# A change to a kernel

A Trainium2 kernel in raw Bass. Each change is traced through the code before it is run; then its result is given, and at the end why.

## The inputs

From the reference program:

~~~python
kernel_name = 'mk_gnn_ffn_d2_gnn_r8_2bf898'
~~~

The reference program's inputs, by name, type and shape:

~~~text
x: float32 [6250, 256]
src: int32 [106250]
dst: int32 [106250]
edge_attr_3: float32 [106250, 3]
L0_gnn_W: float32 [256, 256]
L0_gnn_a_src: float32 [8, 32]
L0_gnn_a_dst: float32 [8, 32]
L0_gnn_edge_W: float32 [256, 3]
L0_gnn_edge_b: float32 [256]
L0_gnn_bias: float32 [256]
L0_ffn_W_fx: float32 [256, 512]
L0_ffn_b_fx: float32 [512]
L0_ffn_W_x: float32 [256, 512]
L0_ffn_b_x: float32 [512]
L0_ffn_W_slice: float32 [64, 64]
L0_ffn_b_slice: float32 [64]
L0_ffn_W_q: float32 [64, 64]
L0_ffn_W_k: float32 [64, 64]
L0_ffn_W_v: float32 [64, 64]
L0_ffn_W_out: float32 [512, 256]
L0_ffn_b_out: float32 [256]
L0_ffn_temperature: float32 [1, 8, 1, 1]
L1_gnn_W_u: float32 [8, 256]
L1_gnn_b_u: float32 [8]
L1_gnn_W_v: float32 [8, 256]
L1_ffn_Wr: float32 [256, 8]
L1_ffn_br: float32 [8]
L1_ffn_ln_g: float32 [8, 256]
L1_ffn_ln_b: float32 [8, 256]
L1_ffn_W1: float32 [8, 256, 1024]
L1_ffn_b1: float32 [8, 1024]
L1_ffn_W2: float32 [8, 1024, 256]
L1_ffn_b2: float32 [8, 256]
~~~

## The kernel

This version passes the check below. Parts that the changes do not touch are left out, as marked.

~~~python
import numpy as np
import concourse.bass as bass
from concourse import mybir
from contextlib import ExitStack
F32 = mybir.dt.float32
BF16 = mybir.dt.bfloat16
I32 = mybir.dt.int32
ALU = mybir.AluOpType
ACT = mybir.ActivationFunctionType
AX = mybir.AxisListType.X
N = 6250
E = 106250
# ... lines 13 to 22 left out
C = 4
# ... lines 24 to 44 left out
    def link(self, ins, wait=True):
# ... lines 46 to 49 left out
    def wait(self, n=None):
# ... lines 51 to 107 left out
def sort_nodes(nc, K, ins, dr):
    with ExitStack() as stack:
        m = Mem(nc, stack)
        J, R, RB, W, GT, PG, B = 2, 10, 5, 10, 10, 5, 2
# ... lines 112 to 133 left out
        drow = m.sb("p_drow", [P, R, EJ], I32)
# ... lines 135 to 183 left out
        idx_ok = m.sem("p_idx_ok"); landed = [m.sem(f"p_landed{r}") for r in range(R)]; used = m.sem("p_used")
# ... lines 185 to 196 left out
        with nc.Block() as block:
# ... lines 198 to 232 left out
            def _(pool):
# ... lines 234 to 264 left out
                for t in range(NT):
                    if t % GT == 0:
                        pool.wait_ge(idx_ok, t // GT + 1)
                    if t >= R:
                        pool.wait_ge(used, t - R + 1)
                    pool.indirect_dma_start(out=drow[:, t % R, :], out_offset=None, in_=dview,
                                            in_offset=bass.IndirectOffsetOnAxis(ap=blk_i[:, t:t + 1], axis=0)
                                            ).then_inc(landed[t % R], 16)
# ... lines 273 to 275 left out
            def _(dve):
# ... lines 277 to 283 left out
                def count(t):
                    dve.wait_ge(landed[t % R], 16 * (t // R) + 16)
                    return v.tensor_scalar(drow[:, t % R, :], drow[:, t % R, :], node[:, t:t + 1], 0.0, ALU.is_lt, ALU.add, accum_out=cnt[:, t:t + 1]).then_inc(used, 1)
# ... lines 287 to 305 left out
                for t in range(R):
# ... lines 307 to 316 left out
                for t in range(R, NT):
# ... lines 318 to 389 left out
            def _(act):
# ... lines 391 to 414 left out
                def group(u, first, last_group):
                    for r in range(W):
# ... lines 417 to 419 left out
                        if r > 0:
                            rows(u, r - 1, first and r - 1 < RB)
# ... lines 422 to 425 left out
            def _(pe):
# ... lines 427 to 452 left out
                def group(u, first, last_group):
                    for r in range(W):
                        if r < W - 1 or not last_group:
                            turn(W * u + (r + 1), (r + 1) % 2)
                        product(W * u + r, r % 2, first and r < 2)
# ... lines 458 to 492 left out
def windows(nc, K, dr, m, dall):
    T = lambda n: m.sem("x_" + n)
    GT = 7
# ... lines 496 to 619 left out
def graph(nc, K, ins, dr, layer):
# ... lines 621 to 625 left out
    with ExitStack() as stack:
# ... lines 627 to 631 left out
        R = 4
        recs = m.sb(L + "recs", [Q, R, REC])
        rows = m.sb(L + "rows", [Q, R, C, RW])
        msg = m.sb(L + "msg", [Q, 2, C, MW])
        al = m.sb(L + "al", [Q, 2, (C + 1) * H])
        dd = m.sb(L + "dd", [Q, 2, (C + 1) * H])
        cs = m.sb(L + "cs", [Q, 2, H])
        accs = m.sb(L + "accs", [Q, MW])
        den = m.sb(L + "den", [Q, H])
        if not vscale:
            accf = m.sb(L + "accf", [Q, MW])
        pA = m.ps(L + "pA", [Q, 2, 512])
        pp = m.ps(L + "pp", [Q, 512])
        if first_layer:
            LW = HD + 2
            ew = m.sb(L + "ew", [128, C, D])
            prod = m.sb(L + "prod", [Q, 2, C * H, LW])
            recT = m.sb(L + "recT", [128, 2, Q])
            pE = m.ps(L + "pE", [Q, 2, C * D])
            pRT = m.ps(L + "pRT", [REC, 512])
        else:
            sdst = K["sdst"]
            fin = m.sb(L + "fin", [Q, D])
        S = lambda n: m.sem(L + n)
        rec_in = [S(f"rec_in{r}") for r in range(R)]; rows_in = [S(f"rows_in{r}") for r in range(R)]
        rows_ok = S("rows_ok"); w_in = S("w_in"); w_zero = S("w_zero"); pace = S("pace"); cch = S("cch"); fch = S("fch")
        recT_ps = S("recT_ps"); recT_ok = S("recT_ok"); enc_ok = S("enc_ok"); enc_free = S("enc_free"); lane_ok = S("lane_ok")
        dd_ok = S("dd_ok"); pp_ok = S("pp_ok"); cs_ok = S("cs_ok"); msg_ok = S("msg_ok"); acc_ok = S("acc_ok"); agg_ok = S("agg_ok"); x_ok = S("x_ok")
        row_of = lambda ap: ap.rearrange("p a h -> p (a h)")
        by_head = lambda ap: ap.rearrange("p (h w) -> p h w" if first_layer else "p (w h) -> p h w", h=H)
        by_chunk_head = lambda ap: ap.rearrange("p a c (h w) -> p (a c) h w" if first_layer else "p a c (w h) -> p (a c) h w", h=H)
        def bounds(eng, t):
            return (eng.value_load(K["ct"][0:1, bass.ds(t, 1)], min_val=0, max_val=CMAX - 2 * WIN),
                    eng.value_load(K["lt"][0:1, bass.ds(t, 1)], min_val=2, max_val=CMAX - WIN))
        def by_tile(eng, body, end):
            def tile(t, lo, last):
                body(t, lo, True, False, False)
                with eng.Fori(lo + 1, last) as i:
                    body(t, i, False, False, False)
                body(t, last, False, True, isinstance(t, int) and t == QT - 1)
                return last
            tile(0, 0, bounds(eng, 0)[1])
            with eng.Fori(1, QT - 1) as t:
                tile(t, *bounds(eng, t))
            end(tile(QT - 1, *bounds(eng, QT - 1)))
        with nc.Block() as block:
            @block.sync
            def _(sp):
                n2 = groups(sp, K)
                if first_layer:
                    sp.wait_ge(w_zero, 2)
                    for j in range(C):
                        sp.dma_start(ew[4 * j + 1:4 * j + 4, j, :], ins["L0_gnn_edge_WT"]).then_inc(w_in, 16)
                        sp.dma_start(ew[REC:REC + 1, j, :], ins["L0_gnn_edge_b"].unsqueeze(0)).then_inc(w_in, 16)
                def load(u, r):
                    sp.dma_start(recs[:, r, :], dr["slots"][:, bass.ds(4 * u + r, 1), :].rearrange("q a c -> q (a c)").bitcast(F32)).then_inc(rec_in[r], 16)
                def relay(u, r):
                    sp.wait_ge(rows_in[r], 16 * C * (u + 1))
                    sp.sem_inc(rows_ok, 1)
                for r in range(R):
                    load(0, r)
                with sp.Fori(0, n2 + (2 if first_layer else 1)) as u:
                    for r in range(R):
                        relay(u, r)
                        if first_layer:
                            sp.wait_ge(recT_ps, 4 * u + (r + 1))
                            sp.sem_inc(pace, 1)
                        load(u + 1, r)
                if first_layer:
                    for r in range(R):
                        sp.wait_ge(rec_in[r], 16 * (n2 + 3))
                        sp.sem_inc(pace, 1)
                else:
                    for r in range(R):
                        relay(n2 + 1, r)
            @block.gpsimd
            def _(pool):
                n2 = groups(pool, K)
                def gather(u, first):
                    for r in range(R):
                        pool.wait_ge(rec_in[r], 16 * u + 16)
                        pool.sem_inc(pace, 1)
                        if not first:
# ... lines 715 to 720 stand in the diff
                gather(0, True)
                with pool.Fori(1, n2 + 2) as u:
                    gather(u, False)
            @block.tensor
            def _(pe):
                t_ = nc.tensor
                n2 = groups(pe, K)
                def transpose(u, r):
                    first = isinstance(u, int) and u == 0 and r == 0
                    u, r = u + r // R, r % R
                    pe.wait_ge(rec_in[r], 16 * u + 16)
                    if not first:
                        pe.sem_inc(pace, 1)
                        pe.wait_ge(recT_ok, 4 * u + r)
                    t_.transpose(pRT[:, 0:Q], recs[:, r, :], K["ident"][:]).then_inc(recT_ps, 1)
                def encode(i, b, early):
                    pe.wait_ge(recT_ok, i + 1)
                    if not early:
                        pe.sem_inc(pace, 1)
                        pe.wait_ge(enc_free, i - 1)
                    for c in range(0, C * D, 512):
                        last = t_.matmul(pE[:, b, c:c + 512], recT[:, b, :], ew[:].rearrange("p c d -> p (c d)")[:, c:c + 512], start=True, stop=True)
                    last.then_inc(enc_ok, 1)
                def aggregate(i, b):
                    pe.wait_ge(msg_ok, i + 1)
                    pe.sem_inc(pace, 1)
                    for j in range(C):
                        t_.matmul(pA[:, b, 0:MW], K["ident"][:], msg[:, b, j, :], start=(j == 0), stop=False)
                    pe.wait_ge(acc_ok, i + 1)
                    t_.matmul(pA[:, b, 0:MW], K["ident"][:], accs[:], start=False, stop=True).then_inc(agg_ok, 1)
                def group(u, first):
                    for r in range(R):
                        i = 4 * u + r
                        if first_layer:
                            encode(i + 2, r % 2, False)
                            transpose(u, r + 3)
                        if not (first and r == 0):
                            aggregate(i - 1, (r - 1) % 2)
                pe.wait_ge(w_zero, 3)
                t_.matmul(pA[:, 1, 0:MW], K["ident"][:], accs[:], start=True, stop=True).then_inc(agg_ok, 1)
                if first_layer:
                    pe.wait_ge(w_in, 32 * C)
                    transpose(0, 0)
                    transpose(0, 1)
                    encode(0, 0, True)
                    transpose(0, 2)
                    encode(1, 1, True)
                peeled(pe, n2 + 2, group)
                aggregate(4 * n2 + 7, 1)
            @block.scalar
            def _(act):
                s = nc.scalar
                def record(i, b):
                    act.wait_ge(recT_ps, i + 1)
                    act.sem_inc(pace, 1)
                    s.activation(row_of(recT[0:REC, b, :]) if not isinstance(b, int) else recT[0:REC, b, :], pRT[:, 0:Q], ACT.Copy).then_inc(recT_ok, 1)
                def lanes(t, i):
                    act.wait_ge(rows_ok, i + 1)
                    act.sem_inc(pace, 1)
                    to = prod[:, bass.ds(i % 2, 1), :, :].rearrange("p a (c h) w -> p (a c) h w", h=H)
                    s.activation(to[:, :, :, HD], rows[:, bass.ds(i % R, 1), :, D:D + H].rearrange("p a c w -> p (a c) w"), ACT.Copy)
                    s.activation(to[:, :, :, HD + 1], over(row_of(dall[:, bass.ds(t, 1), D + H:RW]), 1, C), ACT.Copy).then_inc(lane_ok, 1)
                def body(t, i, opens, closes, ends):
                    b2 = bass.ds(i % 2, 1)
                    if first_layer and not ends:
                        lanes(t + 1 if closes else t, i + 1)
                    act.wait_ge(dd_ok, i + 1)
                    act.sem_inc(pace, 1)
                    if vscale and not (isinstance(i, int) and i == 0):
                        act.wait_ge(agg_ok, i)
                        act.sem_inc(pace, 1)
                    d_ = row_of(dd[:, b2, :])
                    s.activation(by_chunk_head(msg[:, b2, :, :])[:, :, :, HD], d_[:, 0:C * H].rearrange("p (c h) -> p c h", h=H), ACT.Exp)
                    if vscale and opens:
                        s.activation(row_of(cs[:, b2, :]), d_[:, 0:H], ACT.Copy, scale=0.0)
                    elif vscale:
                        s.activation(row_of(cs[:, b2, :]), d_[:, C * H:], ACT.Exp)
                    s.activation(pp[:, 0:C * H], d_[:, 0:C * H], ACT.Exp).then_inc(pp_ok, 1)
                    if first_layer:
                        record(i + 3, bass.ds((i + 1) % 2, 1))
# ... lines 801 to 824 left out
            def _(dve):
# ... lines 826 to 841 left out
                def messages(i):
                    b2, b4 = bass.ds(i % 2, 1), bass.ds(i % R, 1)
# ... lines 844 to 867 left out
                def body(t, i, opens, closes, ends):
# ... lines 869 to 880 left out
                    else:
                        dve.wait_ge(rows_ok, i + 1)
                        dve.sem_inc(pace, 1)
                        ch.link(v.tensor_tensor(heads(sc), rows[:, bass.ds(i % R, 1), :, D:D + H].rearrange("p a c w -> p (a c) w"),
# ... lines 885 to 924 left out
def slice_ffn(nc, K, ins, dr):
    with ExitStack() as stack:
# ... lines 927 to 1006 left out
        with ExitStack() as s2:
            m2 = Mem(nc, s2)
            T = lambda n: m2.sem("f1_" + n)
            XB, W = 6, 6
# ... lines 1011 to 1023 left out
            with nc.Block() as block:
                @block.tensor
                def _(pe):
# ... lines 1027 to 1043 left out
                    def group(u, first, last_group):
                        for r in range(W + 1 if last_group else W):
# ... lines 1046 to 1052 left out
                            for k in range(4):
                                t_.matmul(pTok[k][:, 0:D + 1], sw[0:q, r % 2, k * 128:(k + 1) * 128], xn[0:q, r % XB, :],
                                          start=first and r == 0, stop=ends, skip_group_check=True)
                            if not (first and r == 0):
# ... lines 1057 to 1067 left out
                def _(act):
# ... lines 1069 to 1087 left out
                    def group(u, first, last_group):
                        for r in range(W + 1 if last_group else W):
                            if r + 3 <= W or not last_group:
                                turned(u, r + 3)
                            if r + 4 <= W or not last_group:
                                normed(u, r + 4, first and r + 4 < XB)
                            if not (first and r == 0):
# ... lines 1095 to 1106 left out
                def _(dve):
# ... lines 1108 to 1131 left out
                    def group(u, first, last_group):
                        for r in range(W + 1 if last_group else W):
                            if r + 1 <= W or not last_group:
                                front(u, r + 1, first and r + 1 < 2)
                            back(u, r, first and r < 2)
# ... lines 1137 to 1248 left out
        with ExitStack() as s2:
# ... lines 1250 to 1254 left out
            RB, PB, GT, LAG = 8, 4, 7, 10
# ... lines 1256 to 1365 left out
def experts(nc, K, ins, dr, out):
    with ExitStack() as stack:
# ... lines 1368 to 1379 left out
        with ExitStack() as s2:
# ... lines 1381 to 1386 left out
            GT = 7
# ... lines 1388 to 1416 left out
            B = 4
# ... lines 1418 to 1435 left out
            with nc.Block() as block:
# ... lines 1437 to 1454 left out
                def _(pe):
# ... lines 1456 to 1470 left out
                    def group(u, first, last_group):
                        for b in range(3 if last_group else 2):
                            if b < 2 or not last_group:
                                turn(2 * u + (b + 1), (b + 1) % 2)
                            product(2 * u + b, b % 2, first)
# ... lines 1476 to 1491 left out
                def _(act):
# ... lines 1493 to 1507 left out
                    def group(u, first, last_group):
                        for b in range(3 if last_group else 2):
                            if b < 2 or not last_group:
                                normed(2 * u + (b + 1), (b + 1) % 2)
                            turned(2 * u + b, b % 2, first)
# ... lines 1513 to 1626 left out
        with ExitStack() as s2:
# ... lines 1628 to 1656 left out
            with nc.Block() as block:
                @block.sync
                def _(sp):
# ... lines 1660 to 1665 left out
                    def step(u, first):
# ... lines 1667 to 1672 left out
                def _(pool):
# ... lines 1674 to 1686 left out
                    def add(u, first, left):
                        for b in range(2):
# ... lines 1689 to 1693 left out
                            if not (first and b == 0):
# ... lines 1695 to 1709 left out
                def _(pe):
# ... lines 1711 to 1745 left out
                    def group(u, first, last_group):
# ... lines 1747 to 1758 left out
                def _(act):
# ... lines 1760 to 1781 left out
                    def group(u, first, last_group):
# ... lines 1783 to 1793 left out
                def _(dve):
# ... lines 1795 to 1809 left out
                    def group(u, first, last_group):
                        for b in range(2):
# ... lines 1812 to 1814 left out
                            if not first:
# ... lines 1816 to 1878 left out
~~~

## The check

Each version is built for the chip and then run in the instruction-level simulator with its race detector on. The run must end, and the outputs must be finite and agree with the reference within bounds. A version can fail by a data race, a semaphore race, a deadlock, NaN or inf, wrong values, a read of memory that it has not written, or a refusal by the build. The simulator fills memory that was never written with NaN and refuses most reads of bytes that still belong to an earlier tile. The race detector takes semaphore waits and drains, with what follows from them, as order. Queue order serves between TensorE's matmuls and transposes, except in the row-tile case below; on another engine it does not order a compute instruction's write after an earlier compute instruction's read, whatever the distance. It also counts as data races, when nothing orders them, two engines on one PSUM bank and 32-partition quadrant, reads included; two matmuls from different row tiles of one tiling mode into one bank and quadrant; and two Pool instructions in which different Q7 cores both read or both write the same 16 partitions, the cores being counted from each operand's start partition. A wait on an engine's compute instruction covers its earlier compute instructions. Most reads of SBUF or PSUM bytes last written under another tensor's name are refused, padding included.

## Change 1, to the kernel above

~~~diff
--- before.py
+++ after.py
@@ -715,6 +715,10 @@
                             pool.wait_ge(msg_ok, 4 * (u - 1) + (r + 1))
                             pool.sem_inc(pace, 1)
                         for j in range(C):
+                            if j == 1 and not (first and r == 0):
+                                pr, pu = (r - 1) % R, (u if r > 0 else u - 1)
+                                pool.wait_ge(rows_in[pr], 16 * C * (pu + 1))
+                                pool.sem_inc(pace, 1)
                             pool.indirect_dma_start(out=rows[:, r, j, :], out_offset=None, in_=rows_d,
                                                     in_offset=bass.IndirectOffsetOnAxis(ap=recs[:, r, 4 * j:4 * j + 1].bitcast(I32), axis=0)
                                                     ).then_inc(rows_in[r], 16)
~~~

### Trace

1. The diff has one hunk, in `gather(u, first)` of the Pool block in `graph`. Inside `for j in range(C)`, at `j == 1` and except on the first record of the first group, it adds a wait on `rows_in[pr]` and an increment of `pace`. `pr` is the previous ring slot of R = 4, and `pu` is the group in which that slot was last gathered. No buffer, bank, shape, DMA operand or DMA increment is altered.

2. Indices by hand, with C = 4, so each slot and group adds 4 × 16 = 64 to its semaphore.
 - `gather(0, True)`: r = 0 is skipped. At r = 1, 2, 3 the waits are `rows_in[0]`, `rows_in[1]`, `rows_in[2]` >= 64.
 - u = 1, r = 0: pr = (−1) % 4 = 3, pu = 0, so `rows_in[3]` >= 64. At r = 1: `rows_in[0]` >= 128.
 - u = 10, r = 0: `rows_in[3]` >= 640. At r = 2: `rows_in[1]` >= 704.
 - Last trip, u = n2 + 1: r = 0 gives `rows_in[3]` >= 64(n2 + 1), and r = 3 gives `rows_in[2]` >= 64(n2 + 2).

3. Can any of these values be unreachable? Slot pr received four DMAs in each group from 0 to pu, each ending in `.then_inc(rows_in[r], 16)`, so the total issued is 64(pu + 1). All were issued by Pool earlier in program order than the new wait: at u = 1, r = 0 the `rows_in[3]` DMAs are those of `gather(0, True)`. The count equals the threshold exactly on the first, middle and last trips.

4. Does the wait form a cycle with another engine? The awaited DMAs are already issued; the Trainium skill, in the DMA page, states that DMA engines do not wait on semaphores, and any wait happens on the issuing sequencer beforehand. Their index words in `recs` had landed under `pool.wait_ge(rec_in[r], 16 * u + 16)`. They therefore finish without help from SP, PE, ACT or DVE.
 The engines that wait on the delayed gathers, through `relay`, need slot r's remaining three DMAs. Those follow a wait that always ends. Slot r's `msg_ok` wait stands before the j loop and concerns an older record, 4(u − 1) + r, whose rows were fully issued long before. No cycle appears.

5. Could the threshold be met by the wrong increments? The DMA page warns that two in-flight DMAs sharing one semaphore make an intermediate count ambiguous. Four chunks share `rows_in[pr]`, but the threshold is the full sum of everything issued on it. The next increment of `rows_in[pr]` comes from Pool itself, one or more slots later in its program, after this wait has passed. For pr = 3 waited at u = 1, r = 0, the next gather into slot 3 is u = 1, r = 3. No later increment can stand in.

6. `relay` on SP waits on the same semaphore with `16 * C * (u + 1)`. Is that pair still ordered against slot reuse? Reuse stays behind `pool.wait_ge(msg_ok, 4 * (u - 1) + (r + 1))`, and `messages` follows rows reported through `rows_ok`, which `relay` increments only after its wait; the full DVE chain is partly left out. The hunk removes none of it. A second reader of a semaphore does not consume the count.

7. Is the extra `pool.sem_inc(pace, 1)` harmful? SP, PE, ACT, DVE and Pool all increment `pace` already, without mutual order, in this same wait-then-increment form. No printed line waits on `pace`. An exact count on it would have to sit in the left-out lines, which cannot be judged. It is a plain addition on the engine's own sequencer and touches no tile.

8. Operand legality: `pu + 1` with the `Fori` variable is the same kind of expression as `4 * (u - 1) + (r + 1)` in the wait above. With u the Python integer 0 it is constant, and only r > 0 reaches it, so no negative group occurs. `pr` is always a Python integer, so the list index is valid.

9. Memory order: the j = 0 DMA still follows the `rec_in` and `msg_ok` waits, and j = 1..3 follow one more. Reload of `recs[:, r, :]` stays behind `relay(u, r)`, which needs all four chunks of slot r, so the index words cannot be replaced while Pool is held between j = 0 and j = 1. Both layer variants reach the same reasoning: the non-first layer ends with `relay(n2 + 1, r)`, matching Pool's last group.

10. Weighing: the riskiest addition is Pool's wait on `rows_in[3]` at r = 0, whose group index steps back by one. `(u if r > 0 else u - 1)` closes it with a count of 64u already issued. The change throttles the gathers to roughly one slot ahead and only adds order. The forecast is that the version passes.

Verdict before the run: it passes the check (chance of passing: 94 in 100).

### Result

The version passed the check. It also gave the right result on a Trainium2 chip.

## Why change 1 passed

A near version failed with a semaphore race:

~~~text
SemaphoreRace: Pool (I-3983) waits for semaphore $104 g0_rows_in0 >= 48, which can be met by Pool (I-3970) (incremented it to 16), Pool (I-3973) (incremented it to 32), Pool (I-3976) (incremented it to 48) and also by Pool (I-3973) (incremented it to 32), Pool (I-3976) (incremented it to 48), Pool (I-3979) (incremented it to 64): on hardware the wait may pass after either.
~~~

From that version to this one:

~~~diff
--- before.py
+++ after.py
@@ -715,9 +715,9 @@
                             pool.wait_ge(msg_ok, 4 * (u - 1) + (r + 1))
                             pool.sem_inc(pace, 1)
-                        if not (first and r == 0):
-                            pr, pu = (r - 1) % R, (u if r > 0 else u - 1)
-                            pool.wait_ge(rows_in[pr], 16 * C * pu + 16 * (C - 1))
-                            pool.sem_inc(pace, 1)
                         for j in range(C):
+                            if j == 1 and not (first and r == 0):
+                                pr, pu = (r - 1) % R, (u if r > 0 else u - 1)
+                                pool.wait_ge(rows_in[pr], 16 * C * (pu + 1))
+                                pool.sem_inc(pace, 1)
                             pool.indirect_dma_start(out=rows[:, r, j, :], out_offset=None, in_=rows_d,
                                                     in_offset=bass.IndirectOffsetOnAxis(ap=recs[:, r, 4 * j:4 * j + 1].bitcast(I32), axis=0)
~~~

The easiest break was the new wait's count. Four gathers add to one semaphore, `.then_inc(rows_in[r], 16)` for `j` in `range(C)`, so a slot gains 64 per group. `pool.wait_ge(rows_in[pr], 16 * C * (pu + 1))` asks for everything issued on that slot: 64 at group 0, r = 1. One set of increments gives that value. The next gather into the slot comes three records later on Pool, behind the wait, so no later increment can stand in.

The near version used `16 * C * pu + 16 * (C - 1)`, which is 48 of 64. Its message shows the fault: Pool (I-3983) waits for `g0_rows_in0 >= 48`, which I-3970, I-3973 and I-3976 can meet, and also I-3973, I-3976 and I-3979. Three of four completions cannot say which ones landed. The lines differ in this threshold and in the wait's place, now before `j == 1`; the threshold removes the ambiguity. The rule is in the message, and the Trainium skill's DMA page agrees: DMAs in flight together on one semaphore make an intermediate count ambiguous.

The new wait cannot hang, because its DMAs are issued earlier on Pool and DMA engines wait on no semaphores. The chip run gave the right result too.

The trace in hindsight. The forecast was right. Step 5 decided it: the threshold is "the full sum of everything issued on it", which is just what the near version lacked. Steps 2 and 3 recount correctly: 64 at group 0; 640 and 704 at u = 10; 64(n2 + 1) and 64(n2 + 2) on the last trip.



Step 7 rested partly on left-out lines, since an exact wait on `pace` could stand there; step 6 left the DVE chain partly unseen. The pass settles both doubts for the simulator's check, and the chip gave the right result in its run.

To carry over. When a wait is added on a semaphore that several DMAs in flight share, check that each increment its threshold does not count is ordered after the wait or after the increments it counts.
